# A change to a kernel

A Trainium2 kernel in raw Bass. Each change is traced through the code before it is run; then its result is given, and at the end why.

## The inputs

From the reference program:

~~~python
kernel_name = 'mk_recurrent_d1_jaxref_r8_1e2448'
~~~

The reference program's inputs, by name, type and shape:

~~~text
L0_attn_hidden_states: float32 [2, 512, 512]
L0_attn_in_proj_w: float32 [18560, 512]
L0_attn_conv_w: float32 [10240, 1, 4]
L0_attn_conv_b: float32 [10240]
L0_attn_dt_bias: float32 [128]
L0_attn_D: float32 [128]
L0_attn_norm_w: float32 [8192]
L0_attn_out_proj_w: float32 [512, 8192]
L0_ffn_w1: int32 [5504, 64]
L0_ffn_s1: float32 [11008]
L0_ffn_w2: int32 [5504, 64]
L0_ffn_s2: float32 [11008]
L0_ffn_w3: int32 [5504, 64]
L0_ffn_s3: float32 [11008]
~~~

## The kernel

This version passes the check below. Parts that the changes do not touch are left out, as marked.

~~~python
from contextlib import ExitStack
import concourse.bass as bass
from concourse import mybir
ALU = mybir.AluOpType
ACT = mybir.ActivationFunctionType
F32 = mybir.dt.float32
R32 = mybir.dt.float32r
I32 = mybir.dt.int32
BF16 = mybir.dt.bfloat16
P = 128
SEQS, SEQ, DIM = 2, 512, 512
KT = DIM // P
HEADS, HD = 128, 64
GROUPS, CHUNK = 8, 128
INTER = HEADS * HD
GCH = INTER // GROUPS
HALF = GCH // 2
HH = HALF // HD
NC = SEQ // CHUNK
TT = SEQS * SEQ // P
CONVS = GCH // P + 2
STEPS = 2 * NC
BODIES = SEQS * GROUPS
JOBS = CONVS + 2
NQ = 6
Q_DT, Q_DEC, Q_DR, Q_ECS, Q_CS, Q_CD = range(NQ)
EPS = 1e-5
DT_MIN, DT_MAX = 0.001, 100.0
HIDDEN = 1376
MT = HIDDEN // P
MREST = HIDDEN - MT * P
X_POS = [0, 2, 4, 5, 6, 7, 8, 9]
B_POS, C_POS = 1, 3
X_JOB = [0, 2, 4, 5, 7, 9, 10, 11]
B_JOB, C_JOB, G_JOB, BT_JOB = 1, 3, 6, 8
class Body:
    def __init__(self, n, seq, group):
        self.n, self.seq, self.group = n, seq, group
    def plus(self, d):
        if isinstance(self.n, int):
            return Body(self.n + d, (self.n + d) // GROUPS, (self.n + d) % GROUPS)
        return Body(self.n + d, self.seq, self.group + d)
    def exists(self):
        return not isinstance(self.n, int) or 0 <= self.n < BODIES
    def is_number(self, n):
        return isinstance(self.n, int) and self.n == n
def at(body, s, d):
    s += d
    return body.plus(s // STEPS), s % STEPS
def wait(eng, sem, count):
    if isinstance(count, int) and count <= 0:
        return
    eng.wait_ge(sem, count)
FILL, DRAIN = Body(-1, 0, 0), Body(BODIES, 0, 0)
# ... lines 55 to 67 left out
def build(nc, x, w_conv, w_gate, w_out, w_dt, conv_p, norm_p, head_p, consts, w1q, w1s, w3q, w3s,
# ... lines 69 to 71 left out
    cs_d = nc.dram_tensor("cs_d", (TT, HEADS, CHUNK), F32).ap()
    hp_d = nc.dram_tensor("hp_d", (SEQS, 2 * GROUPS, P, NQ, NC, HH), F32).ap()
    mamba_d = nc.dram_tensor("mamba_d", (TT, P, DIM), F32).ap()
    with ExitStack() as ctx:
        def sem(name):
            return ctx.enter_context(nc.semaphore(name))
        def alloc(stack, name, shape, dt=F32):
            return stack.enter_context(nc.sbuf_tensor(name, [P] + shape, dt))
# ... lines 80 to 83 left out
        main = ExitStack()
# ... lines 85 to 88 left out
        z = alloc(main, "z", [2, SEQ])
        sig = alloc(main, "sig", [SEQ])
        b_t = alloc(main, "b_t", [SEQ])
        c_t = alloc(main, "c_t", [SEQ])
        cw_all = alloc(main, "cw_all", [GROUPS, CONVS, 5])
        nw_all = alloc(main, "nw_all", [GROUPS, 8])
        cw = alloc(main, "cw", [CONVS, 5])
        nw = alloc(main, "nw", [8])
        gate_hi = [alloc(main, f"gate_hi{h}", [KT, HALF], R32) for h in range(2)]
        gate_lo = [alloc(main, f"gate_lo{h}", [KT, HALF], R32) for h in range(2)]
        raw_o = alloc(main, "raw_o", [DIM])
        xt = alloc(main, "xt", [8, SEQ])
        gm = alloc(main, "gm", [NC, CHUNK])
        b_tok = alloc(main, "b_tok", [NC, P])
        gate2 = alloc(main, "gate2", [2, HALF])
        lm = alloc(main, "lm", [HH, CHUNK])
        cs_row = alloc(main, "cs_row", [HH, CHUNK])
        hp = [alloc(main, f"hp{h}", [NQ, NC, HH]) for h in range(2)]
        xdt = alloc(main, "xdt", [2, HALF])
        rstd_in = alloc(main, "rstd_in", [2, NC])
        rstd = alloc(main, "rstd", [NC])
        neg_half = alloc(main, "neg_half", [8])
        four_eps = alloc(main, "four_eps", [1])
        pre = ExitStack()
        x_in = alloc(pre, "x_in", [TT, DIM])
        stage = alloc(pre, "stage", [2 * GROUPS, NQ, NC, HH])
        wdt_raw = alloc(pre, "wdt_raw", [KT, P])
        wdt_hi = alloc(pre, "wdt_hi", [KT, P], R32)
        qt = [alloc(pre, f"qt{q}", [TT, CHUNK]) for q in range(NQ)]
        wdt_lo = alloc(pre, "wdt_lo", [KT, P], R32)
        heads = alloc(pre, "heads", [3])
        bn = alloc(pre, "bn", [TT, 6])
        mv = alloc(pre, "mv", [TT, 2])
        ln_r = alloc(pre, "ln_r", [TT])
        ones = alloc(pre, "ones", [CHUNK])
        pre.close()
        wout_hi, wout_lo = [], []
# ... lines 126 to 155 left out
        bank = [ctx.enter_context(nc.psum_tensor(f"bank{i}", [P, 512], F32)) for i in range(8)]
        ps_a, ps_g, ps_t, ps_yoff, ps_ydiag, ps_s, ps_o = bank[0:2], *bank[2:8]
# ... lines 158 to 166 left out
        xnlo_done = sem("xnlo_done")
        wdt_s = sem("wdt_s")
        wdtlo_s = sem("wdtlo_s")
        dtp_done = sem("dtp_done")
        pa = sem("pa")
        pd = sem("pd")
        qt_tr = sem("qt_tr")
        qt_ev = sem("qt_ev")
        cs_out = sem("cs_out")
        hp_out = sem("hp_out")
        init_p = sem("init_p")
        rawc_in = [sem(f"rawc_in{i}") for i in range(2)]
        rawg_in = sem("rawg_in")
        rawo_in = sem("rawo_in")
        hp_in = [sem(f"hp_in{i}") for i in range(2)]
        row_in = sem("row_in")
        whi_c, whi_g, whi_o = sem("whi_c"), sem("whi_g"), sem("whi_o")
        wn_o = sem("wn_o")
        wlo_c, wlo_g, wlo_o = sem("wlo_c"), sem("wlo_g"), sem("wlo_o")
        a_done = sem("a_done")
        a_free = sem("a_free")
        cw_half = sem("cw_half")
        cw_done, nw_done = sem("cw_done"), sem("nw_done")
        tap0 = sem("tap0")
        taps = sem("taps")
        th_done = sem("th_done")
        sig_done = sem("sig_done")
        conv_done = sem("conv_done")
        chi_done = sem("chi_done")
        clo_done = sem("clo_done")
        gm_done = sem("gm_done")
# ... lines 198 to 203 left out
        slo_done = sem("slo_done")
        y_done = sem("y_done")
        st_done = sem("st_done")
        s_done = sem("s_done")
# ... lines 208 to 210 left out
        yg_done = sem("yg_done")
        sq_done = sem("sq_done")
        rv_done = sem("rv_done")
        ty_done = sem("ty_done")
        yhi_done = sem("yhi_done")
        ylo_done = sem("ylo_done")
        o_done = sem("o_done")
        part0_done = sem("part0_done")
        part_done = sem("part_done")
        zero_done = sem("zero_done")
        acc_done = sem("acc_done")
        gate_done = sem("gate_done")
        tg_done = sem("tg_done")
        g2_done = sem("g2_done")
        seg_done = sem("seg_done")
        exp_done = sem("exp_done")
        sc_done = sem("sc_done")
        mamba_out = sem("mamba_out")
        q_in = [sem(f"q_in{i}") for i in range(3)]
        sh_in = sem("sh_in")
        nib_done = [sem(f"nib_done{i}") for i in range(3)]
        val_done = [sem(f"val_done{i}") for i in range(3)]
        fhi_done = [sem(f"fhi_done{i}") for i in range(3)]
        flo_done = [sem(f"flo_done{i}") for i in range(3)]
        up_done = sem("up_done")
        fs_done = sem("fs_done")
        fm_done = sem("fm_done")
        hhi_done = sem("hhi_done")
        hlo_done = sem("hlo_done")
        dn_done = sem("dn_done")
        g_done = sem("g_done")
# ... lines 242 to 246 left out
        N_CHAIN_ACT = 3 * SEQS + 1 + TT
        def store_out(sp, t):
            sp.wait_ge(r2_done, t + 1)
            sp.dma_start(out_t[t], fh[:, t % 2, :]).then_inc(o_out[t % 2], 16)
        @block.sync
        def _(sp):
# ... lines 253 to 260 left out
            sp.dma_start(nw_all[:, :, :], norm_p).then_inc(small_in, 16)
            def load_conv(body, pos):
                wait(sp, wlo_c, CONVS * body.n + pos - 1)
                sp.dma_start(raw_c[:, pos % 2, :], w_conv[body.group, pos]).then_inc(rawc_in[pos % 2], 16)
            def load_gate(body, pos):
                wait(sp, wlo_g, 8 * body.n + pos)
                sp.dma_start(raw_g[:, :], w_gate[body.group, pos]).then_inc(rawg_in, 16)
            def load_out(body, pos):
                wait(sp, wlo_o, 8 * body.n + pos)
                sp.dma_start(raw_o[:, :], w_out[body.group, pos]).then_inc(rawo_in, 16)
            def load_hp(body, h):
                wait(sp, t_done, STEPS * (body.n - 1) + NC * h + NC)
                wait(sp, xd_done, STEPS * (body.n - 1) + NC * h + NC)
                sp.dma_start(hp[h][:, :, :, :], hp_d[body.seq, 2 * body.group + h]).then_inc(hp_in[h], 16)
            def load_row(body, s):
                wait(sp, seg_done, HH * (STEPS * body.n + s))
                sp.dma_start(cs_row[:, :, :],
                             cs_d[NC * body.seq + s % NC,
                                  bass.ds(2 * HH * body.group + HH * (s // NC), HH), :].partition_broadcast(P)
                             ).then_inc(row_in, 16)
            def step(body, s):
                for bd, pos in conv_pieces(*at(body, s, 1)) + late_pieces(*at(body, s, 1)):
                    if bd.exists() and not (bd.is_number(0) and pos < 2):
                        load_conv(bd, pos)
                bd, pos = gate_piece(*at(body, s, 1))
                if bd.exists() and not (bd.is_number(0) and pos == 0):
                    load_gate(bd, pos)
                bd, pos = out_piece(*at(body, s, 1))
                if bd.exists() and not (bd.is_number(0) and pos == 0):
                    load_out(bd, pos)
                if s == 0 and body.exists():
                    load_hp(body, 1)
                if s == 2 and body.is_number(0):
                    sp.wait_ge(hp_out, 16 * SEQS)
                if s == 5 and body.plus(1).exists() and not body.is_number(-1):
                    load_hp(body.plus(1), 0)
                bd, s2 = at(body, s, 2)
                if bd.exists() and not (bd.is_number(0) and s2 == 0):
                    load_row(bd, s2)
                if s == 2 and body.is_number(GROUPS):
                    sp.wait_ge(acc_done, 4 * GROUPS)
                    sp.dma_start(mamba_d[0:NC].rearrange("t p d -> p t d"), acc[:, :, :]).then_inc(mamba_out, 16)
# ... lines 303 to 315 left out
            def load_up(m, m_rows):
                for i, (wq, ws) in enumerate(((w1q, w1s), (w3q, w3s))):
                    wait(sp, flo_done[i], m)
                    v = [t[:, :].rearrange("p (k j) -> p k j", k=KT)[:, :, 0:m_rows] for t in (q_raw[i], q_s[i])]
                    sp.dma_start(v[0], wq[:, :, bass.ds(m * P, m_rows)]).then_inc(q_in[i], 16)
                    sp.dma_start(v[1], ws[:, :, bass.ds(m * P, m_rows)]).then_inc(q_in[i], 16)
            def load_down(m, m_rows):
                wait(sp, flo_done[2], m)
                sp.dma_start(q_raw[2][0:m_rows, :], w2q[bass.ds(m * P, m_rows), :]).then_inc(q_in[2], 16)
                sp.dma_start(q_s[2][0:m_rows, :], w2s[bass.ds(m * P, m_rows), :]).then_inc(q_in[2], 16)
            def ahead(s):
                if s == 2:
                    sp.wait_ge(a_done, JOBS * (BODIES - 1) + X_JOB[7] + 1)
                    load_up(0, P)
                    load_down(0, P)
                    sp.dma_start(shl[:, :], shifts[0]).then_inc(sh_in, 16)
                    sp.dma_start(shr[:, :], shifts[1]).then_inc(sh_in, 16)
                if s == 5:
                    load_up(1, P)
# ... lines 335 to 337 left out
            def load_q(m, k, rows):
                load_up(m, rows)
                load_down(m - 1, P)
# ... lines 341 to 356 left out
        def _(pe):
            def project(body, pos, job, w):
                pe.wait_ge(wlo_c, CONVS * body.n + pos + 1)
                wait(pe, a_free, JOBS * body.n + job - 1)
                t = slice(body.seq * SEQ, (body.seq + 1) * SEQ)
                split_mm(pe, ps_a[job % 2][:, :], [
                    (conv_hi[w][:, k, :], conv_lo[w][:, k, :], xn_hi[:, k, t], xn_lo[:, k, t])
                    for k in range(KT)]).then_inc(a_done, 1)
            def step(body, s):
                n = STEPS * body.n + s
                nx = body.plus(1)
                bd, k = at(body, s, 5)
# ... lines 369 to 371 left out
                if pv.exists():
                    pe.wait_ge(yg_done, n)
                    wait(pe, xdt_done, n + 1 if body.exists() else n)
                    for k in range(4):
                        mm = pe.transpose(ps_t[:, k * P:(k + 1) * P], yt[:, (s - 1) % 2, k * P:(k + 1) * P],
                                          ident[:, :])
                    mm.then_inc(ty_done, 1)
                c, h = s % NC, s // NC
                if body.exists():
                    if body.is_number(0) and s == 0:
                        pe.wait_ge(qt_ev, NQ * SEQS)
                    wait(pe, t_done, n)
                    pe.wait_ge(xdt_done, n + 1)
                    pe.wait_ge(sc_done, n + 1)
                    for j in range(HH):
                        mm = pe.matmul(ps_ydiag[:, j * HD:(j + 1) * HD], lm[:, j, :],
                                       xdt[:, s % 2, j * HD:(j + 1) * HD], start=True, stop=True)
                    if c > 0:
                        if s == 1:
                            pe.wait_ge(clo_done, body.n + 1)
                        pe.wait_ge(slo_done, 6 * body.n + 3 * h + c)
                        l = slice(c * CHUNK, (c + 1) * CHUNK)
                        mm = split_mm(pe, ps_yoff[:, :], [(c_hi[:, l], c_lo[:, l], state_hi[:, :], state_lo[:, :])])
                    mm.then_inc(y_done, 1)
                bd, k = at(body, s, 5)
                if bd.exists() and k < 2:
                    project(bd, (B_POS, C_POS)[k], (B_JOB, C_JOB)[k], 2)
                if nx.exists() and s == 7:
                    wait(pe, a_free, JOBS * nx.n + BT_JOB - 1)
                    for cc in range(NC):
                        t = slice(cc * CHUNK, (cc + 1) * CHUNK)
                        mm = pe.transpose(ps_a[BT_JOB % 2][:, t], b_t[:, t], ident[:, :])
                    mm.then_inc(a_done, 1)
                bd, s1 = at(body, s, 1)
                if bd.exists():
                    hg = s1 // NC
                    if s1 % NC == 0:
                        pe.wait_ge(wlo_g, 8 * bd.n + 4 * hg + 4)
                    if bd.is_number(0) and s1 == 0:
                        pe.wait_ge(qt_ev, NQ * (SEQS - 1) + 1)
                    wait(pe, g2_done, n)
# ... lines 413 to 433 left out
                if bd.exists():
                    if s1 % NC == 0:
                        pe.wait_ge(conv_done, CONVS * bd.n + X_POS[4 * (s1 // NC) + 3] + 1)
                    if bd.is_number(0) and s1 == 0:
                        pe.wait_ge(qt_ev, NQ * (SEQS - 1) + 2)
                    wait(pe, ylo_done, n)
                    for k in range(4):
                        mm = pe.transpose(ps_t[:, k * P:(k + 1) * P],
                                          xt[:, 4 * (s1 // NC) + k, (s1 % NC) * P:(s1 % NC + 1) * P], ident[:, :])
                    mm.then_inc(tx_done, 1)
                if nx.exists() and s == 6:
                    pe.wait_ge(conv_done, CONVS * nx.n + C_POS + 1)
                    wait(pe, a_free, JOBS * nx.n + G_JOB - 1)
                    for cc in range(NC):
                        t = slice(cc * CHUNK, (cc + 1) * CHUNK)
                        mm = pe.matmul(ps_a[G_JOB % 2][:, t], b_t[:, t], c_t[:, t], start=True, stop=True)
                    mm.then_inc(a_done, 1)
            pe.wait_ge(small_in, 16 * 5)
            for t in range(TT):
                pe.wait_ge(xn_done, t + 1)
                wait(pe, xnlo_done, t - 1)
                for k in range(KT):
                    mm = pe.transpose(ps_a[t % 2][:, k * P:(k + 1) * P], x_in[:, t, k * P:(k + 1) * P], ident[:, :])
                mm.then_inc(xnt_done, 1)
            pe.wait_ge(xnlo_done, TT)
            pe.wait_ge(xnhi_done, TT)
# ... lines 460 to 467 left out
            for b in range(SEQS):
# ... lines 469 to 471 left out
                for q in range(NQ):
                    i = NQ * b + q
                    wait(pe, qt_ev, i - NQ + 1)
                    for c in range(NC):
                        mm = pe.transpose(qt_bank[q][:, c * P:(c + 1) * P], qt[q][:, NC * b + c, :], ident[:, :])
                    mm.then_inc(qt_tr, 1)
            step(FILL, 7)
            def up(m, k, rows, b, i):
                t = slice(b * SEQ, (b + 1) * SEQ)
                pe.wait_ge(flo_done[i], m + 1)
                wait(pe, fm_done, 2 * m - 2 + b)
                mm = split_mm(pe, bank[4 * k + 2 * b + i][0:rows, :], [
                    (up_hi[i][k][:, kk, 0:rows], up_lo[i][k][:, kk, 0:rows], xn_hi[:, kk, t], xn_lo[:, kk, t])
                    for kk in range(KT)])
                if i == 1:
                    mm.then_inc(up_done, 1)
            def ahead(s):
                if s == 5:
                    pe.wait_ge(a_free, JOBS * (BODIES - 1) + X_JOB[7] + 1)
                    up(0, 0, P, 0, 0)
                if s == 6:
                    up(0, 0, P, 0, 1)
                if s == 7:
                    pe.wait_ge(g2_done, STEPS * BODIES)
                    up(0, 0, P, 1, 0)
            over_bodies(pe, step, ahead)
            up(0, 0, P, 1, 1)
            pe.wait_ge(acc_done, 4 * BODIES)
            def tile(m, k, rows):
                for b in range(SEQS):
                    for i in range(2):
                        up(m, k, rows, b, i)
            over_tiles(pe, tile)
            rows = [P] * MT + [MREST]
            for t in range(TT):
# ... lines 507 to 510 left out
                for m, r in enumerate(rows):
# ... lines 512 to 515 left out
                    for i, (a, b) in enumerate(((h_hi, w2_hi), (h_hi, w2_lo), (h_lo, w2_hi))):
                        mm = pe.matmul(bank[4 + t % 4][:, :], a[0:r, m, o], b[0:r, m, :],
                                       start=(m == 0 and i == 0), stop=(m == MT and i == 2))
                mm.then_inc(dn_done, 1)
        @block.scalar
        def _(act):
            def step(body, s):
                n = STEPS * body.n + s
                pp, s2 = at(body, s, -2)
                if pp.exists() and s2 < NC:
                    if pp.is_number(0) and s2 == 0:
                        act.wait_ge(hp_out, 16 * SEQS)
                    act.wait_ge(o_done, n - 1)
                    wait(act, acc_done, NC * (pp.n - 1) + s2 + 1)
                    act.activation(part[:, s2, :], ps_o[:, :], ACT.Copy).then_inc(part0_done, 1)
                if s == 0 and body.exists():
                    act.wait_ge(conv_done, CONVS * body.n + C_POS + 1)
                    wait(act, y_done, n)
                    act.activation(c_hi[:, :], c_t[:, :], ACT.Copy).then_inc(chi_done, 1)
                weights(body, s)
                work(body, s)
            def conv_weights(pieces):
                for bd, pos in pieces:
                    if bd.exists():
                        w = conv_slot(pos)
                        act.wait_ge(rawc_in[pos % 2], 16 * ((CONVS // 2) * bd.n + pos // 2 + 1))
                        wait(act, a_done, conv_slot_uses(bd, pos))
                        act.activation(conv_hi[w][:, :, :], raw_c[:, pos % 2, :].rearrange("p (k j) -> p k j", k=KT),
                                       ACT.Copy).then_inc(whi_c, 1)
            def weights(body, s):
                conv_weights(conv_pieces(body, s))
                bd, pos = gate_piece(body, s)
                if bd.exists():
                    act.wait_ge(rawg_in, 16 * (8 * bd.n + pos + 1))
                    wait(act, gate_done, STEPS * (bd.n - 1) + NC * (pos // 4) + NC)
                    act.activation(gate_hi[pos // 4][:, pos % 4, :], raw_g[:, :], ACT.Copy).then_inc(whi_g, 1)
                bd, pos = out_piece(body, s)
                if bd.exists():
# ... lines 554 to 562 left out
                    act.wait_ge(wn_o, 8 * bd.n + pos + 1)
                    wait(act, o_done, STEPS * (bd.n - 1) + NC * (pos // 4) + NC)
                    act.activation(wout_hi[pos // 4][:, pos % 4, :], raw_o[:, :], ACT.Copy).then_inc(whi_o, 1)
            def last_tap(bd, pos, job):
                ci = CONVS * bd.n + pos
                if pos == 0:
                    act.wait_ge(cw_done, bd.n + 1)
                act.wait_ge(a_done, JOBS * bd.n + job + 1)
                wait(act, conv_done, ci - 1)
                act.activation(z[:, pos % 2, :], ps_a[job % 2][:, :], ACT.Identity, scale=cw[:, pos, 3:4],
                               bias=cw[:, pos, 4:5]).then_inc(tap0, 1)
            def sigmoid(bd, pos):
                ci = CONVS * bd.n + pos
                act.wait_ge(taps, 3 * (ci + 1))
                wait(act, conv_done, ci)
                act.activation(sig[:, :], z[:, pos % 2, :], ACT.Tanh).then_inc(th_done, 1)
                act.wait_ge(th_done, ci + 1)
                act.activation(sig[:, :], sig[:, :], ACT.Copy, bias=1.0).then_inc(sig_done, 1)
            def work(body, s):
                n = STEPS * body.n + s
                pv, ps = at(body, s, -1)
                if pv.exists() and ps % NC < NC - 1:
                    act.wait_ge(s_done, 6 * pv.n + 3 * (ps // NC) + ps % NC + 1)
                    wait(act, y_done, n)
                    act.activation(state_hi[:, :], state[:, :], ACT.Copy).then_inc(shi_done, 1)
                cb, k = at(body, s, 5)
# ... lines 589 to 595 left out
                if pv.exists():
                    act.wait_ge(yg_done, n)
                    wait(act, sq_done, n - 1)
                    wait(act, rv_done, 3 * (4 * pv.n + max(ps - NC, 0)))
                    act.activation(junk[:, :], yt[:, (s - 1) % 2, :], ACT.Square,
                                   scale=GCH ** -0.5,
                                   accum_out=rstd_in[:, ps // NC, ps % NC:ps % NC + 1]).then_inc(sq_done, 1)
                if cb.exists():
                    if k in (1, 2):
                        sigmoid(cb, (B_POS, C_POS)[k - 1])
                    sigmoid(cb, X_POS[k])
                if cb.exists() and k == 1:
                    last_tap(cb, C_POS, C_JOB)
                bd, s1 = at(body, s, 1)
                if bd.exists():
                    act.wait_ge(seg_done, HH * (n + 2))
                    act.activation(lm[:, :, :], lm[:, :, :], ACT.Exp).then_inc(exp_done, 1)
                    act.wait_ge(gate_done, n + 2)
                    wait(act, yg_done, n)
                    act.activation(gate2[:, s1 % 2, :], ps_g[:, :], ACT.Tanh, scale=0.5).then_inc(tg_done, 1)
                if cb.exists() and k == 0:
                    last_tap(cb, B_POS, B_JOB)
                if not body.is_number(-1):
                    conv_weights(late_pieces(body, s))
            for t in range(TT):
                act.wait_ge(xnt_done, t + 1)
                act.activation(xn_hi[:, :, t * P:(t + 1) * P],
                               ps_a[t % 2][:, :].rearrange("p (k j) -> p k j", k=KT), ACT.Copy).then_inc(xnhi_done, 1)
            act.wait_ge(wdt_in, 16)
            act.activation(wdt_hi[:, :, :], wdt_raw[:, :, :], ACT.Copy).then_inc(wdt_s, 1)
            weights(FILL, 2)
            weights(FILL, 3)
# ... lines 628 to 632 left out
            for b in range(SEQS):
                act.wait_ge(pa, b + 1)
                act.activation(qt[Q_DR][:, half[b], :], qt[Q_DEC][:, half[b], :], ACT.Exp, scale=-1.0).then_inc(pa, 1)
            for b in range(SEQS):
                act.wait_ge(pa, SEQS + b + 1)
# ... lines 638 to 641 left out
            act.wait_ge(pd, 4 * SEQS + TT)
            act.dma_start(cs_d.rearrange("t h l -> h t l"), qt[Q_CS][:, :, :]).then_inc(cs_out, 16)
            act.activation(qt[Q_ECS][:, :, :], qt[Q_CS][:, :, :], ACT.Exp).then_inc(pa, 1)
            for c in range(TT):
                act.activation(qt[Q_DEC][:, c, :], qt[Q_CS][:, c, :], ACT.Exp, bias=qt[Q_CS][:, c, CHUNK - 1:CHUNK],
# ... lines 647 to 665 left out
            def unpack(m, k, rows, parts):
                for i in parts:
                    act.wait_ge(val_done[i], m + 1)
                    if i < 2:
                        wait(act, up_done, 2 * m - 2)
                        act.activation(up_hi[i][k][:, :, 0:rows],
                                       q_s[i][:, :].rearrange("p (k j) -> p k j", k=KT)[:, :, 0:rows],
                                       ACT.Copy).then_inc(fhi_done[i], 1)
                    else:
                        act.activation(w2_hi[0:rows, m, :], q_s[i][0:rows, :], ACT.Copy).then_inc(fhi_done[i], 1)
            def ahead(s):
                if s == 3:
                    act.wait_ge(conv_done, CONVS * BODIES)
                    act.wait_ge(wlo_g, 8 * BODIES)
                if s in (3, 4):
                    unpack(0, 0, P, UP[s - 3:s - 2])
                if s == 7:
                    unpack(1, 1, P, UP)
# ... lines 684 to 686 left out
            def hidden(m, k, rows):
                for b in range(SEQS):
                    act.wait_ge(up_done, 2 * m + b + 1)
                    wait(act, fm_done, 2 * m + b - 1)
                    act.activation(fa[0:rows, b, :], bank[4 * k + 2 * b][0:rows, :], ACT.Silu).then_inc(fs_done, 1)
                for b in range(SEQS):
                    act.wait_ge(fm_done, 2 * m + b + 1)
                    act.activation(h_hi[0:rows, m, b * SEQ:(b + 1) * SEQ], fh[0:rows, b, :],
                                   ACT.Copy).then_inc(hhi_done, 1)
# ... lines 696 to 703 left out
        def _(dve):
            def step(body, s):
# ... lines 706 to 717 left out
                if body.exists():
                    dve.wait_ge(tx_done, n + 1)
                    if c == 0:
                        dve.wait_ge(hp_in[h], 16 * (body.n + 1))
                    wait(dve, y_done, n - 1)
                    wait(dve, xd_done, n - 1)
                    dve.tensor_tensor(by_head(xdt[:, s % 2, :]), by_head(ps_t[:, :]), column(hp[h], Q_DT, c),
# ... lines 725 to 738 left out
                def conv(bd, pos, job):
                    ci = CONVS * bd.n + pos
                    dve.wait_ge(tap0, ci + 1)
                    for d in range(1, 4):
                        if d > 1:
                            dve.wait_ge(taps, 3 * ci + d - 1)
                        ins = dve.scalar_tensor_tensor(z[:, pos % 2, d:SEQ], ps_a[job % 2][:, 0:SEQ - d],
                                                       cw[:, pos, 3 - d:4 - d], z[:, pos % 2, d:SEQ],
                                                       ALU.mult, ALU.add)
                        ins.then_inc(taps, 1)
                    dve.wait_ge(taps, 3 * ci + 3)
                    dve.sem_inc(a_free, 1)
# ... lines 751 to 770 left out
                if pv.exists() and pc < NC - 1:
                    dve.wait_ge(shi_done, si + 1)
                    wait(dve, y_done, n)
                    dve.tensor_tensor(state_lo[:, :], state[:, :], state_hi[:, :].bitcast(F32),
                                      ALU.subtract).then_inc(slo_done, 1)
                if cb.exists():
                    conv(cb, X_POS[k], X_JOB[k])
                if pv.exists():
                    dve.wait_ge(yhi_done, n)
                    wait(dve, o_done, n - 1)
                    dve.tensor_tensor(y_lo[:, :, :], ps_t[:, :].rearrange("p (k j) -> p k j", k=4),
                                      y_hi[:, :, :].bitcast(F32), ALU.subtract).then_inc(ylo_done, 1)
                if body.exists():
                    dve.wait_ge(y_done, n + 1)
                    wait(dve, ty_done, n - 1)
                    wait(dve, sq_done, n - 1)
                    if c == 0:
                        dve.tensor_copy(yt[:, s % 2, :], ps_ydiag[:, :]).then_inc(t_done, 1)
                    else:
                        t0 = 6 * body.n + 3 * h + c
                        dve.tensor_tensor(by_head(yt[:, s % 2, :]), by_head(ps_yoff[:, :]),
                                          column(hp[h], Q_ECS, c), ALU.mult).then_inc(t0_done, 1)
                        dve.wait_ge(t0_done, t0)
                        dve.tensor_tensor(yt[:, s % 2, :], ps_ydiag[:, :], yt[:, s % 2, :], ALU.add
                                          ).then_inc(t_done, 1)
                bd, s1 = at(body, s, 1)
                if bd.exists():
                    c1, h1 = s1 % NC, s1 // NC
                    if c1 == 0:
                        dve.wait_ge(hp_in[h1], 16 * (bd.n + 1))
                    dve.wait_ge(row_in, 16 * (n + 2))
                    wait(dve, y_done, n + 1)
                    for j in range(HH):
                        dve.tensor_scalar(lm[:, j, :], cs_row[:, j, :], hp[h1][:, Q_CS, c1, j:j + 1], 0.0,
                                          ALU.subtract, ALU.min).then_inc(seg_done, 1)
                    if s in (4, 5) and isinstance(body.n, int) and body.n % GROUPS == 0:
                        if body.n:
                            dve.wait_ge(mamba_out, 16)
                        else:
                            dve.wait_ge(hp_out, 16 * SEQS)
                        dve.memset(acc[:, 2 * s - 8:2 * s - 6, :], 0.0).then_inc(zero_done, 1)
                if pp.exists() and s2 >= NC:
                    dve.wait_ge(part_done, NC * pp.n + c2 + 1)
                    dve.wait_ge(rv_done, 3 * (NC * pp.n + c2 + 1))
                    dve.wait_ge(zero_done, 2 * (pp.seq + 1))
                    wait(dve, acc_done, NC * pp.n + c2)
                    dve.scalar_tensor_tensor(acc[:, c2, :], part[:, c2, :], rstd[:, c2:c2 + 1],
                                             acc[:, c2, :], ALU.mult, ALU.add).then_inc(acc_done, 1)
                if cb.exists() and k == 1:
                    conv(cb, C_POS, C_JOB)
                if bd.exists():
                    dve.wait_ge(exp_done, n + 2)
                    if s1 == 0:
                        dve.wait_ge(a_free, JOBS * bd.n + G_JOB + 1)
                    dve.tensor_tensor(lm[:, :, :], lm[:, :, :], gm[:, c1, :].unsqueeze(1).broadcast_to((P, HH, CHUNK)),
                                      ALU.mult).then_inc(sc_done, 1)
                    dve.wait_ge(tg_done, n + 2)
                    dve.scalar_tensor_tensor(gate2[:, s1 % 2, :], gate2[:, s1 % 2, :], 1.0, ps_g[:, :], ALU.add,
                                             ALU.mult).then_inc(g2_done, 1)
            for b in range(SEQS):
                for t in range(NC * b, NC * b + NC):
                    dve.wait_ge(x_in_s[t], 16)
                    dve.bn_stats(bn[:, t, :], x_in[:, t, :]).then_inc(bn_done, 1)
                for t in range(NC * b, NC * b + NC):
                    dve.wait_ge(bn_done, NC * b + t + 1)
                    dve.bn_aggr(mv[:, t, :], bn[:, t, :]).then_inc(bn_done, 1)
            for b in range(SEQS):
                dve.wait_ge(lnr_done, 2 * b + 2)
                for t in range(NC * b, NC * b + NC):
                    dve.tensor_scalar(x_in[:, t, :], x_in[:, t, :], mv[:, t, 0:1], ln_r[:, t:t + 1], ALU.subtract,
                                      ALU.mult).then_inc(xn_done, 1)
            dve.wait_ge(small_in, 16 * 5)
            dve.tensor_scalar(cw_all[:, :, :, :], cw_all[:, :, :, :], 0.5, None, ALU.mult).then_inc(cw_half, 1)
            dve.memset(ones[:, :], 1.0).then_inc(pd, 1)
            for t in range(TT):
                dve.wait_ge(xnhi_done, t + 1)
                o = slice(t * P, (t + 1) * P)
                dve.tensor_tensor(xn_lo[:, :, o], ps_a[t % 2][:, :].rearrange("p (k j) -> p k j", k=KT),
                                  xn_hi[:, :, o].bitcast(F32), ALU.subtract).then_inc(xnlo_done, 1)
            dve.wait_ge(wdt_s, 1)
            dve.tensor_tensor(wdt_lo[:, :, :], wdt_raw[:, :, :], wdt_hi[:, :, :].bitcast(F32),
                              ALU.subtract).then_inc(wdtlo_s, 1)
            step(FILL, 2)
            n_pd = 1
# ... lines 855 to 866 left out
            for b in range(SEQS):
                dve.wait_ge(pd, 2 + SEQS + b)
                dve.tensor_scalar(qt[Q_DT][:, half[b], :], qt[Q_DT][:, half[b], :], DT_MIN, DT_MAX, ALU.max,
                                  ALU.min).then_inc(pd, 1)
            n_pd += SEQS
            dve.wait_ge(pd, n_pd)
            dve.tensor_scalar(qt[Q_CD][:, :, :], qt[Q_DT][:, :, :], heads[:, 2:3], None, ALU.mult).then_inc(pd, 1)
            n_pd += 1
            dve.wait_ge(pd, n_pd)
# ... lines 876 to 881 left out
            for b in range(SEQS):
# ... lines 883 to 889 left out
                dve.tensor_copy(qt[Q_CD][:, half[b], :],
                                qt[Q_ECS][:, half[b], CHUNK - 1:CHUNK].broadcast_to((P, NC, CHUNK))).then_inc(pd, 1)
                n_pd += 2
                if b == 0:
# ... lines 894 to 917 left out
            def ahead(s):
                if s in (3, 4):
                    unpack(0, 0, P, UP[s - 3:s - 2])
                if s == 7:
                    unpack(1, 1, P, UP)
            over_bodies(dve, step, ahead)
            unpack(0, 0, P, DOWN)
            def hidden(m, k, rows):
                for b in range(SEQS):
                    dve.wait_ge(fs_done, 2 * m + b + 1)
                    wait(dve, hlo_done, 2 * m + b - 1)
                    dve.tensor_tensor(fh[0:rows, b, :], bank[4 * k + 2 * b + 1][0:rows, :], fa[0:rows, b, :],
                                      ALU.mult).then_inc(fm_done, 1)
# ... lines 931 to 936 left out
        def _(pool):
            pool.memset(neg_half[:, :], -0.5).then_inc(init_p, 1)
            pool.memset(four_eps[:, :], 4 * EPS).then_inc(init_p, 1)
            for b in range(SEQS):
                t = slice(NC * b, NC * b + NC)
                pool.wait_ge(bn_done, 2 * NC * (b + 1))
                pool.tensor_scalar(ln_r[:, t], mv[:, t, 1], EPS, None, ALU.add).then_inc(lnr_done, 1)
                if b == 0:
                    pool.wait_ge(init_p, 2)
                pool.wait_ge(lnr_done, 2 * b + 1)
                pool.tensor_tensor(ln_r[:, t], ln_r[:, t], neg_half[:, t], ALU.pow).then_inc(lnr_done, 1)
            def conv_weights(pieces):
                for bd, pos in pieces:
                    if bd.exists():
                        w = conv_slot(pos)
                        pool.wait_ge(whi_c, CONVS * bd.n + pos + 1)
                        pool.wait_ge(rawc_in[pos % 2], 16 * ((CONVS // 2) * bd.n + pos // 2 + 1))
                        wait(pool, a_done, conv_slot_uses(bd, pos))
                        pool.tensor_tensor(conv_lo[w][:, :, :],
                                           raw_c[:, pos % 2, :].rearrange("p (k j) -> p k j", k=KT),
                                           conv_hi[w][:, :, :].bitcast(F32), ALU.subtract).then_inc(wlo_c, 1)
            def weights(body, s):
                conv_weights(conv_pieces(body, s))
                bd, pos = gate_piece(body, s)
                if bd.exists():
                    pool.wait_ge(whi_g, 8 * bd.n + pos + 1)
                    pool.tensor_tensor(gate_lo[pos // 4][:, pos % 4, :], raw_g[:, :],
                                       gate_hi[pos // 4][:, pos % 4, :].bitcast(F32), ALU.subtract).then_inc(wlo_g, 1)
                bd, pos = out_piece(body, s)
                if bd.exists():
                    pool.wait_ge(whi_o, 8 * bd.n + pos + 1)
                    pool.tensor_tensor(wout_lo[pos // 4][:, pos % 4, :], raw_o[:, :],
                                       wout_hi[pos // 4][:, pos % 4, :].bitcast(F32), ALU.subtract).then_inc(wlo_o, 1)
            def step(body, s):
                n = STEPS * body.n + s
                c, h = s % NC, s // NC
                if body.exists():
                    pool.wait_ge(xdt_done, n + 1)
                    wait(pool, st_done, 6 * body.n + 3 * h + c)
                    if c == 0:
                        pool.wait_ge(hp_in[h], 16 * (body.n + 1))
                    pool.tensor_tensor(by_head(xw[:, :]), by_head(xdt[:, s % 2, :]), column(hp[h], Q_DEC, c),
                                       ALU.mult).then_inc(xw_done, 1)
                    wait(pool, tadd_done, n)
                    pool.tensor_tensor(by_head(xd[:, :]), by_head(xdt[:, s % 2, :]), column(hp[h], Q_DR, c),
                                       ALU.mult).then_inc(xd_done, 1)
                    if c in (1, 2):
                        pool.wait_ge(slo_done, 6 * body.n + 3 * h + c)
                        pool.tensor_tensor(by_head(state[:, :]), by_head(state[:, :]), column(hp[h], Q_CD, c),
                                           ALU.mult).then_inc(sd_done, 1)
                weights(body, s)
                work(body, s)
            def work(body, s):
                n = STEPS * body.n + s
                def silu(bd, pos, dst):
                    pool.wait_ge(sig_done, CONVS * bd.n + pos + 1)
                    pool.tensor_tensor(dst, z[:, pos % 2, :], sig[:, :], ALU.mult).then_inc(conv_done, 1)
# ... lines 994 to 1000 left out
                if cb.exists():
                    wait(pool, tx_done, STEPS * (cb.n - 1) + NC * (k // 4) + NC)
                    silu(cb, X_POS[k], xt[:, k, :])
                if body.exists():
# ... lines 1005 to 1010 left out
                    if s == 0:
                        pool.wait_ge(chi_done, body.n + 1)
                        wait(pool, y_done, n)
                        pool.tensor_tensor(c_lo[:, :], c_t[:, :], c_hi[:, :].bitcast(F32),
                                           ALU.subtract).then_inc(clo_done, 1)
                pv, ps = at(body, s, -1)
                if pv.exists() and ps >= NC:
# ... lines 1018 to 1035 left out
            def unpack(m, k, rows, parts):
                for i in parts:
                    pool.wait_ge(fhi_done[i], m + 1)
                    if i < 2:
                        v = q_s[i][:, :].rearrange("p (k j) -> p k j", k=KT)[:, :, 0:rows]
                        pool.tensor_tensor(up_lo[i][k][:, :, 0:rows], v, up_hi[i][k][:, :, 0:rows].bitcast(F32),
                                           ALU.subtract).then_inc(flo_done[i], 1)
                    else:
                        pool.tensor_tensor(w2_lo[0:rows, m, :], q_s[i][0:rows, :], w2_hi[0:rows, m, :].bitcast(F32),
                                           ALU.subtract).then_inc(flo_done[i], 1)
            def ahead(s):
                if s in (3, 4):
                    unpack(0, 0, P, UP[s - 3:s - 2])
                if s == 7:
                    unpack(1, 1, P, UP)
# ... lines 1051 to 1053 left out
            def hidden(m, k, rows):
                for b in range(SEQS):
                    t = slice(b * SEQ, (b + 1) * SEQ)
                    pool.wait_ge(hhi_done, 2 * m + b + 1)
                    pool.tensor_tensor(h_lo[0:rows, m, t], fh[0:rows, b, :], h_hi[0:rows, m, t].bitcast(F32),
                                       ALU.subtract).then_inc(hlo_done, 1)
            staggered(pool, unpack, hidden)
            for t in range(TT):
                pool.wait_ge(r1_done, t + 1)
                pool.tensor_tensor(fh[:, t % 2, :], fh[:, t % 2, :], q_s[t % 2][:, :], ALU.add).then_inc(r2_done, 1)
N_CHAIN_DVE = 4 * SEQS + TT + 3
def split_mm(pe, dst, terms):
    for i, (a_hi, a_lo, b_hi, b_lo) in enumerate(terms):
        pe.matmul(dst, a_hi, b_hi, start=(i == 0), stop=False)
        pe.matmul(dst, a_hi, b_lo, start=False, stop=False)
        mm = pe.matmul(dst, a_lo, b_hi, start=False, stop=(i == len(terms) - 1))
    return mm
def by_head(ap):
    return ap.rearrange("p (h d) -> p h d", d=HD)
def column(hp, q, c):
    return hp[:, q, c, :].unsqueeze(2).broadcast_to((P, HH, HD))
def conv_slot(pos):
    return 2 if pos in (B_POS, C_POS) else X_POS.index(pos) % 2
def conv_slot_uses(body, pos):
    if pos == B_POS:
        return JOBS * (body.n - 1) + C_JOB + 1
    if pos == C_POS:
        return JOBS * body.n + B_JOB + 1
    k = X_POS.index(pos)
    return JOBS * body.n + X_JOB[k - 2] + 1 if k >= 2 else JOBS * (body.n - 1) + X_JOB[k + 6] + 1
def conv_pieces(body, s):
    bd, k = at(body, s, 6)
    return [(bd, X_POS[k])] + ([(bd, B_POS)] if k == 0 else [])
def late_pieces(body, s):
    bd, k = at(body, s, 6)
    return [(bd, C_POS)] if k == 1 else []
def gate_piece(body, s):
    return at(body, s, 5)
def out_piece(body, s):
    return at(body, s, 3)
def over_tiles(eng, tile, first=1):
    if first == 1:
        tile(1, 1, P)
    with eng.Fori(1, MT // 2) as i:
        for k in range(2):
            tile(i * 2 + k, k, P)
    tile(MT, MT % 2, MREST)
UP, DOWN = (0, 1), (2,)
def staggered(eng, unpack, hidden):
    hidden(0, 0, P)
    with eng.Fori(1, MT // 2) as i:
        for k in range(2):
            unpack(i * 2 + k, k, P, UP)
            unpack(i * 2 + (k - 1), 1 - k, P, DOWN)
            hidden(i * 2 + (k - 1), 1 - k, P)
    unpack(MT, MT % 2, MREST, UP)
    unpack(MT - 1, (MT - 1) % 2, P, DOWN)
    hidden(MT - 1, (MT - 1) % 2, P)
    unpack(MT, MT % 2, MREST, DOWN)
    hidden(MT, MT % 2, MREST)
def kernel(**inputs):
# ... lines 1115 to 1124 left out
    def conv_order(x, b, c, axis):
        parts = np.split(x, 8, axis)
        return np.concatenate([parts[0], b, parts[1], c] + parts[2:], axis)
# ... lines 1128 to 1140 left out
    def up(w, s):
        q = w.reshape(HIDDEN, KT, 64).transpose(2, 1, 0)
        sc = s.reshape(HIDDEN, KT, 2).transpose(2, 1, 0)
        return (np.broadcast_to(q[None], (2, 64, KT, HIDDEN)).reshape(P, KT, HIDDEN),
                np.broadcast_to(sc[:, None], (2, 64, KT, HIDDEN)).reshape(P, KT, HIDDEN))
# ... lines 1146 to 1157 left out
    for name, v in ins.items():
        arrays[name + "_dram"] = v = keep(v)
        args[name] = nc.dram_tensor(name + "_dram", v.shape, mybir.dt.from_np(v.dtype), kind="ExternalInput").ap()
    args["out"] = nc.dram_tensor("out_dram", (SEQS, SEQ, DIM), F32, kind="ExternalOutput").ap()
# ... lines 1162 to 1164 left out
~~~

## The check

Each version is built for the chip and then run in the instruction-level simulator with its race detector on. The run must end, and the outputs must be finite and agree with the reference within bounds. A version can fail by a data race, a semaphore race, a deadlock, NaN or inf, wrong values, a read of memory that it has not written, or a refusal by the build. The simulator fills memory that was never written with NaN and refuses most reads of bytes that still belong to an earlier tile.

## Change 1, to the kernel above

~~~diff
--- before.py
+++ after.py
@@ -101,8 +101,7 @@
         gm = alloc(main, "gm", [NC, CHUNK])
         b_tok = alloc(main, "b_tok", [NC, P])
         gate2 = alloc(main, "gate2", [2, HALF])
-        lm = alloc(main, "lm", [HH, CHUNK])
-        cs_row = alloc(main, "cs_row", [HH, CHUNK])
+        lm = [alloc(main, f"lm{i}", [HH, CHUNK]) for i in range(2)]
         hp = [alloc(main, f"hp{h}", [NQ, NC, HH]) for h in range(2)]
         xdt = alloc(main, "xdt", [2, HALF])
         rstd_in = alloc(main, "rstd_in", [2, NC])
@@ -223,6 +222,7 @@
         tg_done = sem("tg_done")
         g2_done = sem("g2_done")
         seg_done = sem("seg_done")
+        low_done = sem("low_done")
         exp_done = sem("exp_done")
         sc_done = sem("sc_done")
         mamba_out = sem("mamba_out")
@@ -273,8 +273,8 @@
                 wait(sp, xd_done, STEPS * (body.n - 1) + NC * h + NC)
                 sp.dma_start(hp[h][:, :, :, :], hp_d[body.seq, 2 * body.group + h]).then_inc(hp_in[h], 16)
             def load_row(body, s):
-                wait(sp, seg_done, HH * (STEPS * body.n + s))
-                sp.dma_start(cs_row[:, :, :],
+                wait(sp, y_done, STEPS * body.n + s - 1)
+                sp.dma_start(lm[s % 2][:, :, :],
                              cs_d[NC * body.seq + s % NC,
                                   bass.ds(2 * HH * body.group + HH * (s // NC), HH), :].partition_broadcast(P)
                              ).then_inc(row_in, 16)
@@ -384,7 +384,7 @@
                     pe.wait_ge(xdt_done, n + 1)
                     pe.wait_ge(sc_done, n + 1)
                     for j in range(HH):
-                        mm = pe.matmul(ps_ydiag[:, j * HD:(j + 1) * HD], lm[:, j, :],
+                        mm = pe.matmul(ps_ydiag[:, j * HD:(j + 1) * HD], lm[s % 2][:, j, :],
                                        xdt[:, s % 2, j * HD:(j + 1) * HD], start=True, stop=True)
                     if c > 0:
                         if s == 1:
@@ -608,8 +608,8 @@
                     last_tap(cb, C_POS, C_JOB)
                 bd, s1 = at(body, s, 1)
                 if bd.exists():
-                    act.wait_ge(seg_done, HH * (n + 2))
-                    act.activation(lm[:, :, :], lm[:, :, :], ACT.Exp).then_inc(exp_done, 1)
+                    act.wait_ge(low_done, n + 2)
+                    act.activation(lm[s1 % 2][:, :, :], lm[s1 % 2][:, :, :], ACT.Exp).then_inc(exp_done, 1)
                     act.wait_ge(gate_done, n + 2)
                     wait(act, yg_done, n)
                     act.activation(gate2[:, s1 % 2, :], ps_g[:, :], ACT.Tanh, scale=0.5).then_inc(tg_done, 1)
@@ -799,10 +799,11 @@
                     if c1 == 0:
                         dve.wait_ge(hp_in[h1], 16 * (bd.n + 1))
                     dve.wait_ge(row_in, 16 * (n + 2))
-                    wait(dve, y_done, n + 1)
-                    for j in range(HH):
-                        dve.tensor_scalar(lm[:, j, :], cs_row[:, j, :], hp[h1][:, Q_CS, c1, j:j + 1], 0.0,
-                                          ALU.subtract, ALU.min).then_inc(seg_done, 1)
+                    dve.tensor_tensor(lm[s1 % 2][:, :, :], lm[s1 % 2][:, :, :],
+                                      hp[h1][:, Q_CS, c1, :].unsqueeze(2).broadcast_to((P, HH, CHUNK)),
+                                      ALU.subtract).then_inc(seg_done, 1)
+                    dve.wait_ge(seg_done, n + 2)
+                    dve.tensor_scalar(lm[s1 % 2][:, :, :], lm[s1 % 2][:, :, :], 0.0, None, ALU.min).then_inc(low_done, 1)
                     if s in (4, 5) and isinstance(body.n, int) and body.n % GROUPS == 0:
                         if body.n:
                             dve.wait_ge(mamba_out, 16)
@@ -822,7 +823,8 @@
                     dve.wait_ge(exp_done, n + 2)
                     if s1 == 0:
                         dve.wait_ge(a_free, JOBS * bd.n + G_JOB + 1)
-                    dve.tensor_tensor(lm[:, :, :], lm[:, :, :], gm[:, c1, :].unsqueeze(1).broadcast_to((P, HH, CHUNK)),
+                    dve.tensor_tensor(lm[s1 % 2][:, :, :], lm[s1 % 2][:, :, :],
+                                      gm[:, c1, :].unsqueeze(1).broadcast_to((P, HH, CHUNK)),
                                       ALU.mult).then_inc(sc_done, 1)
                     dve.wait_ge(tg_done, n + 2)
                     dve.scalar_tensor_tensor(gate2[:, s1 % 2, :], gate2[:, s1 % 2, :], 1.0, ps_g[:, :], ALU.add,
~~~

### Trace

1. The hunks in order.
- Allocation: `lm` and `cs_row` become the list `lm[0]`, `lm[1]`, each `[HH, CHUNK]`.
- Semaphores: `low_done` is new. `seg_done` stays, now one increment per step instead of HH.
- SP `load_row`: the wait becomes `y_done >= STEPS*n + s - 1`, the destination becomes `lm[s % 2]`, and the semaphore is still the single `row_in`.
- PE: ydiag reads `lm[s % 2]`.
- ACT: Exp works on `lm[s1 % 2]` after `low_done >= n + 2`.
- DVE: the `y_done` wait and the HH `tensor_scalar` ops go. In their place stand one in-place subtract (`seg_done`), a wait, and one in-place min (`low_done`).
- DVE: the gm multiply works on `lm[s1 % 2]`.

2. Space. HH = 512/64 = 8, so each of the old tiles holds 8*128*4 = 4096 bytes per partition. The two new tiles have the same sizes in the same place, so the later addresses do not move.

3. Operands. The subtract has two SBUF inputs: `lm[s1 % 2]`, shape (P, 8, 128), and `hp[h1][:, Q_CS, c1, :]`, shape (P, 8), unsqueezed and broadcast to (P, 8, 128). Both start at partition 0, so the quadrant rule for two SBUF inputs is satisfied. The min uses one immediate with `None` as the second scalar, a form already used on `cw_all`. Arithmetic: the old op computed min(cs_row - cs_j, 0), and the new pair computes the same.

4. Buffer reuse. Let m be the global step. Row m goes to `lm[m % 2]`, since STEPS = 8 is even. The previous holder is step m-2. PE increments `y_done` once per step, so the end of step m-2 gives count m-1. `load_row` waits for exactly m-1. Row 2 waits for 1, row 9 for 8, row 127 for 126. The increment is on the step's last ydiag or yoff matmul, and the Trainium skill's TensorE page says matmuls complete in program order, so the ydiag reads are finished. The write-after-read on `lm` closes. Rows 0 and 1 have counts -1 and 0, which `wait` drops; both buffers are unused then.

5. Chain on one buffer, at DVE step n with m = n+1. `row_in >= 16*(n+2)`, subtract (`seg_done` reaches n+2), wait `seg_done >= n + 2`, min (`low_done` n+2), ACT Exp after `low_done >= n + 2`, multiply after `exp_done >= n + 2`, PE at step m after `sc_done >= m + 1`. At n = -1 every count is 1 (16 for `row_in`), and at n = 126 every count is 128 (2048 for `row_in`). The same-engine read-after-write between subtract and min has its wait. This chain is complete, provided the `row_in` wait really means that row m has landed.

6. Removed DVE wait `y_done >= n + 1`. It protected the single `lm` from PE's reads of step n. The new write is to the other buffer, and in a body step DVE has already passed `dve.wait_ge(y_done, n + 1)` before the t_done op. Nothing is lost here.

7. `hp` lifetime. The subtract for step m runs in DVE step m-1, before `t_done` of step m, and `load_hp` waits for `t_done` of the last step of that half. It is covered.

8. Deadlock? SP at step n waits for `y_done >= n + 1`, which needs PE step n, hence `sc_done >= n + 1`, hence row n, issued at SP step n-2. Formerly SP waited for the segs of step n+1, themselves behind `y_done >= n + 1`. The new wait is weaker, so no cycle appears in it.

9. The removed SP wait had a second role. Formerly row n+2 was issued only after `seg_done >= HH*(n+2)`, meaning after the DVE ops on row n+1, which follow `dve.wait_ge(row_in, 16 * (n + 2))`. One row transfer was in flight at a time. Does `y_done >= n + 1` still imply that row n+1 was received?

10. Run at n = 0. Row 1 is issued at SP FILL step 7. Row 2 is issued at SP step 0 after `y_done >= 1`. `y_done` 1 comes from PE step 0, which waits for `xdt_done >= 1`, `sc_done >= 1` and the qt evacuations. `sc_done` 1 comes from DVE FILL step 7, behind `row_in >= 16`, row 0 only. `xdt_done` 1 comes early in DVE step 0. The wait `row_in >= 32` for row 1 stands later in DVE step 0, after DVE's own `y_done >= 1`. So `y_done` 1 precedes the row 1 wait, and row 2 may be issued while row 1 is in flight.

11. Can the other SP waits supply the missing order? At step n, `load_gate` waits for the prior gate piece, made by Pool in `weights` of step n, after ACT's `weights` of step n. ACT has then finished `work` of step n-1, which waited for `low_done >= n + 1`, thus row n. `load_out` gives the same point. The conv loads wait for pieces no later than that point. None reaches `low_done` n+2, the one for row n+1. `load_hp(body, 1)` waits for `t_done` and `xd_done` of the previous body.

12. A middle trip, n = 50: row 52 is issued after `y_done >= 51`; row 51 was issued after `y_done >= 50`, and its wait is `row_in >= 832`. If row 51 has posted only part, row 52's increments can complete 832. Last trip, n = 125: row 127 may overlap row 126 in the same manner, with DVE waiting for 2032. Both rows are on the SP queue, but the Trainium skill's DMA page says completion is not FIFO per issuing engine and that two in-flight DMAs sharing one semaphore can satisfy the earlier wait too soon; it calls for one semaphore per in-flight slot.

13. The start may have the same exposure. Row 1 has no effective wait, and whether SP receives row 0 first lies in left-out lines. The finding does not need this, because step 10 uses only the printed step code. Other double-buffered loads, `rawc_in[pos % 2]` and `hp_in[h]`, have a semaphore per slot; `row_in` has one for two slots.

14. Weighing. Slots, counts of the compute chain, operands and space hold. The fault is that `row_in >= 16*(n+2)` can be met by increments of row n+2 in place of row n+1. A possible consequence is DVE subtracting on `lm[(n+1) % 2]` while its DMA still writes it, but the ambiguous wait is the root and is met at the first rows. The forecast is a semaphore race on `row_in`, with a data race on `lm` as the next likeliest report.

Verdict before the run: it fails with a semaphore race (chance of passing: 7 in 100).

### Result

The version failed with a semaphore race.

~~~text
SemaphoreRace: SP (I-113) increments semaphore 132:row_in from 32 to 48 and is not ordered after DVE (I-8214)'s wait for it >= 32, which can be met by SP (I-104) (incremented it to 32) and also by this update: on hardware the wait may pass after either.
~~~

## Trying a fix

Step 12's fault at the first rows of step 10: SP I-113, taking `row_in` from 32 to 48, is row 2, and DVE I-8214 waits for row 1 at 32. Each slot of `lm` needs its own semaphore; an SP wait on row 1 would again forbid overlapping loads.

~~~diff
--- before.py
+++ after.py
@@ -179,5 +179,5 @@
         rawo_in = sem("rawo_in")
         hp_in = [sem(f"hp_in{i}") for i in range(2)]
-        row_in = sem("row_in")
+        row_in = [sem(f"row_in{i}") for i in range(2)]
         whi_c, whi_g, whi_o = sem("whi_c"), sem("whi_g"), sem("whi_o")
         wn_o = sem("wn_o")
@@ -278,5 +278,5 @@
                              cs_d[NC * body.seq + s % NC,
                                   bass.ds(2 * HH * body.group + HH * (s // NC), HH), :].partition_broadcast(P)
-                             ).then_inc(row_in, 16)
+                             ).then_inc(row_in[s % 2], 16)
             def step(body, s):
                 for bd, pos in conv_pieces(*at(body, s, 1)) + late_pieces(*at(body, s, 1)):
@@ -799,5 +799,5 @@
                     if c1 == 0:
                         dve.wait_ge(hp_in[h1], 16 * (bd.n + 1))
-                    dve.wait_ge(row_in, 16 * (n + 2))
+                    dve.wait_ge(row_in[s1 % 2], 16 * ((STEPS // 2) * bd.n + s1 // 2 + 1))
                     dve.tensor_tensor(lm[s1 % 2][:, :, :], lm[s1 % 2][:, :, :],
                                       hp[h1][:, Q_CS, c1, :].unsqueeze(2).broadcast_to((P, HH, CHUNK)),
~~~

Row m now counts only rows of its parity: 16 for rows 0 and 1, 1024 for rows 126 and 127. Its slot's next increment follows `y_done >= m + 1`, hence `sc_done >= m + 1`, hence DVE's wait for row m. One more semaphore is small. Row 0 is likely loaded through `load_row` in left-out lines. The remaining risk is a later tile that shares the bytes of `lm[1]`, now read by PE where `cs_row` was free earlier. Chance of passing: 86 in 100.

The patched version passed the check.

The pass confirms per-slot counts for `row_in` and bears out the likely loading of row 0 through the left-out lines: the run neither deadlocked nor read unwritten memory. The patched version was not run on a chip. This is a cure that adds no wait and keeps both `lm` slots and the overlap of their loads, at the cost of one more semaphore. The feared clash over the bytes of `lm[1]` was not reported.

## Why change 1 failed

The deciding rule is on the Trainium skill's DMA page: one semaphore per in-flight slot, because a later DMA's early completions can fill an earlier DMA's count. Before the change, `wait(sp, seg_done, HH * (STEPS * body.n + s))` held each load until DVE had used the previous row. The page reports partly stale chunks on trn2 from a shared semaphore, so a chip could subtract on a row not fully landed. That harm was not run here.

The trace in hindsight. The forecast of a semaphore race on `row_in` was right. Step 10 decided it, by showing that the third row can be issued before DVE reaches its wait for the second. Step 12's further counts hold when recomputed: row 51 waits for 832 and row 126 for 2032. Step 13 said the start may have the same exposure but left the order of row 0 to left-out lines; the message names only the wait for 32, so that exposure is not shown. The data race on `lm` that step 14 ranked second was not reported, and in the patched version each wait counts only its own slot's rows.

To carry over. When loads share one semaphore and a load's wait is weakened, as here where one landing buffer became two, check whether the next load's increments are ordered after the consumer's wait on the previous load, or after the increments which that wait counts. If they are ordered after neither, either restore such an order or give each slot its own DMA semaphore with counts recomputed per slot, and make the same check for each slot.
